# Start of the kernel: order of the input and constant loads across the two DMA queues, and the point where the first modulation columns are taken up

A Trainium2 kernel in raw Bass, reviewed for correctness before it was run.

## The reference

~~~python
import numpy as np
import jax
import jax.numpy as jnp
def _softmax(x, axis=-1):
    return jax.nn.softmax(x, axis=axis)
def _gelu(x):
    return jax.nn.gelu(x, approximate=True)
def _silu(x):
    return jax.nn.silu(x)
def _sigmoid(x):
    return jax.nn.sigmoid(x)
def _layernorm(x, axis=-1, eps=1e-05):
    m = jnp.mean(x, axis=axis, keepdims=True)
    v = jnp.var(x, axis=axis, keepdims=True)
    return (x - m) / jnp.sqrt(v + eps)
def _scatter_add(tgt, idx, src, axis=0):
    return tgt.at[idx].add(src)
def _segment_sum(src, seg, n):
    return jax.ops.segment_sum(src, seg, n)
kernel_name = 'mk_adaln_d1_jaxref_r8_2e1a45'
def setup_inputs(seed: int=0):
    np.random.seed(seed)
    _w = jnp.asarray
    def _L0_attn_setup():
        import jax, jax.numpy as jnp
        import numpy as np
        import math
        NH, NKV, D = (32, 8, 128)
        def _alibi_slopes(n):
            cp2 = 2 ** math.floor(math.log2(n))
            base = 2.0 ** (-8.0 / cp2)
            slopes = base ** np.arange(1, cp2 + 1, dtype=np.float32)
            if cp2 != n:
                extra_base = 2.0 ** (-4.0 / cp2)
                extra = extra_base ** np.arange(1, 1 + 2 * (n - cp2), 2, dtype=np.float32)
                slopes = np.concatenate([slopes, extra])
            return slopes.astype(np.float32)
        key = jax.random.key(seed)
        k1, k2, k3 = jax.random.split(key, 3)
        B, S, H = (4, 128, 512)
        qkv_out = NH * D + 2 * NKV * D
        return {'hidden_states': jax.random.normal(k1, (B, S, H), jnp.float32) * 0.02, 'w_qkv': jax.random.normal(k2, (H, qkv_out), jnp.float32) * 0.02, 'w_o': jax.random.normal(k3, (NH * D, H), jnp.float32) * 0.02}
    _L0_attn_in = _L0_attn_setup()
    def _L0_ffn_setup():
        import jax, jax.numpy as jnp
        import numpy as np
        HIDDEN = 512
        INTER = 1376
        GROUPSIZE = 128
        PACK = 8
        def dequant_gptq(qweight, scales, zeros, groupsize):
            K = qweight.shape[0] * PACK
            N = qweight.shape[1]
            k = jnp.arange(K)
            q = qweight[k // PACK, :] >> (k % PACK * 4)[:, None] & 15
            n = jnp.arange(N)
            z = zeros[:, n // PACK] >> (n % PACK * 4)[None, :] & 15
            s = scales.astype(jnp.float32)
            zp = (z.astype(jnp.float32) + 1.0) * s
            g = k // groupsize
            return q.astype(jnp.float32) * s[g] - zp[g]
        key = jax.random.key(seed)
        ks = jax.random.split(key, 11)
        imax = 2147483647
        G_h = HIDDEN // GROUPSIZE
        G_i = (INTER + GROUPSIZE - 1) // GROUPSIZE
        x = (jax.random.normal(ks[0], (2, 256, HIDDEN), dtype=jnp.float32) * 0.5).astype(jnp.float16)
        return {'x': x, 'gate_qweight': jax.random.randint(ks[1], (HIDDEN // PACK, INTER), 0, imax, dtype=jnp.int32), 'gate_scales': (jax.random.uniform(ks[2], (G_h, INTER), dtype=jnp.float32) * 0.01 + 0.001).astype(jnp.float16), 'gate_zeros': jax.random.randint(ks[3], (G_h, INTER // PACK), 0, imax, dtype=jnp.int32), 'up_qweight': jax.random.randint(ks[4], (HIDDEN // PACK, INTER), 0, imax, dtype=jnp.int32), 'up_scales': (jax.random.uniform(ks[5], (G_h, INTER), dtype=jnp.float32) * 0.01 + 0.001).astype(jnp.float16), 'up_zeros': jax.random.randint(ks[6], (G_h, INTER // PACK), 0, imax, dtype=jnp.int32), 'down_qweight': jax.random.randint(ks[7], (INTER // PACK, HIDDEN), 0, imax, dtype=jnp.int32), 'down_scales': (jax.random.uniform(ks[8], (G_i, HIDDEN), dtype=jnp.float32) * 0.01 + 0.001).astype(jnp.float16), 'down_zeros': jax.random.randint(ks[9], (G_i, HIDDEN // PACK), 0, imax, dtype=jnp.int32)}
    _L0_ffn_in = _L0_ffn_setup()
    _L0_c = _w((lambda *s: np.random.randn(*s).astype(np.float32) * 0.05)(1, 512))
    _L0_wmod = _w((lambda *s: np.random.randn(*s).astype(np.float32) * 0.05)(512, 6 * 512) * 512 ** (-0.5))
    _d = {'L0_attn_hidden_states': _L0_attn_in['hidden_states'], 'L0_attn_w_qkv': _L0_attn_in['w_qkv'], 'L0_attn_w_o': _L0_attn_in['w_o'], 'L0_ffn_gate_qweight': _L0_ffn_in['gate_qweight'], 'L0_ffn_gate_scales': _L0_ffn_in['gate_scales'], 'L0_ffn_gate_zeros': _L0_ffn_in['gate_zeros'], 'L0_ffn_up_qweight': _L0_ffn_in['up_qweight'], 'L0_ffn_up_scales': _L0_ffn_in['up_scales'], 'L0_ffn_up_zeros': _L0_ffn_in['up_zeros'], 'L0_ffn_down_qweight': _L0_ffn_in['down_qweight'], 'L0_ffn_down_scales': _L0_ffn_in['down_scales'], 'L0_ffn_down_zeros': _L0_ffn_in['down_zeros'], 'L0_c': _L0_c, 'L0_wmod': _L0_wmod}
    _x0 = _d['L0_attn_hidden_states']
    _d['L0_attn_hidden_states'] = jax.random.normal(jax.random.fold_in(jax.random.key(seed), 1), (1, 1024, 512), dtype=_x0.dtype)
    del _x0
    return _d
def reference(L0_attn_hidden_states, L0_attn_w_qkv, L0_attn_w_o, L0_ffn_gate_qweight, L0_ffn_gate_scales, L0_ffn_gate_zeros, L0_ffn_up_qweight, L0_ffn_up_scales, L0_ffn_up_zeros, L0_ffn_down_qweight, L0_ffn_down_scales, L0_ffn_down_zeros, L0_c, L0_wmod):
    def _L0_attn_ref(hidden_states, w_qkv, w_o):
        import jax, jax.numpy as jnp
        import numpy as np
        import math
        NH, NKV, D = (32, 8, 128)
        def _alibi_slopes(n):
            cp2 = 2 ** math.floor(math.log2(n))
            base = 2.0 ** (-8.0 / cp2)
            slopes = base ** np.arange(1, cp2 + 1, dtype=np.float32)
            if cp2 != n:
                extra_base = 2.0 ** (-4.0 / cp2)
                extra = extra_base ** np.arange(1, 1 + 2 * (n - cp2), 2, dtype=np.float32)
                slopes = np.concatenate([slopes, extra])
            return slopes.astype(np.float32)
        B, S, H = hidden_states.shape
        G = NH // NKV
        scale = D ** (-0.5)
        qkv = hidden_states @ w_qkv
        q = qkv[..., :NH * D].reshape(B, S, NKV, G, D)
        k = qkv[..., NH * D:NH * D + NKV * D].reshape(B, S, NKV, D)
        v = qkv[..., NH * D + NKV * D:].reshape(B, S, NKV, D)
        scores = jnp.einsum('bqhgd,bkhd->bhgqk', q, k) * scale
        slopes = jnp.asarray(_alibi_slopes(NH)).reshape(NKV, G)
        pos = jnp.arange(S)
        rel = pos[:, None] - pos[None, :]
        sqrt_dist = jnp.sqrt(jnp.maximum(rel, 0).astype(jnp.float32))
        bias = -slopes[:, :, None, None] * sqrt_dist
        bias = jnp.where(rel[None, None] >= 0, bias, -jnp.inf)
        attn = jax.nn.softmax(scores + bias[None], axis=-1)
        out = jnp.einsum('bhgqk,bkhd->bqhgd', attn, v).reshape(B, S, NH * D)
        return out @ w_o
    def _L0_ffn_ref(x, gate_qweight, gate_scales, gate_zeros, up_qweight, up_scales, up_zeros, down_qweight, down_scales, down_zeros):
        import jax, jax.numpy as jnp
        import numpy as np
        HIDDEN = 512
        INTER = 1376
        GROUPSIZE = 128
        PACK = 8
        def dequant_gptq(qweight, scales, zeros, groupsize):
            K = qweight.shape[0] * PACK
            N = qweight.shape[1]
            k = jnp.arange(K)
            q = qweight[k // PACK, :] >> (k % PACK * 4)[:, None] & 15
            n = jnp.arange(N)
            z = zeros[:, n // PACK] >> (n % PACK * 4)[None, :] & 15
            s = scales.astype(jnp.float32)
            zp = (z.astype(jnp.float32) + 1.0) * s
            g = k // groupsize
            return q.astype(jnp.float32) * s[g] - zp[g]
        B, S, H = x.shape
        x2 = x.reshape(-1, H).astype(jnp.float32)
        Wg = dequant_gptq(gate_qweight, gate_scales, gate_zeros, GROUPSIZE)
        Wu = dequant_gptq(up_qweight, up_scales, up_zeros, GROUPSIZE)
        Wd = dequant_gptq(down_qweight, down_scales, down_zeros, GROUPSIZE)
        gate = x2 @ Wg
        up = x2 @ Wu
        inter = gate * jax.nn.sigmoid(gate) * up
        out = (inter @ Wd).astype(jnp.float16)
        return out.reshape(B, S, H)
    x = L0_attn_hidden_states
    mod = (_silu(L0_c) @ L0_wmod).reshape(L0_c.shape[0], 6, 1, -1)
    sa, ca, ga, sb, cb, gb = (mod[:, 0], mod[:, 1], mod[:, 2], mod[:, 3], mod[:, 4], mod[:, 5])
    ga = (2 * (ga >= 0) - 1) * jnp.maximum(jnp.abs(ga), 0.25)
    gb = (2 * (gb >= 0) - 1) * jnp.maximum(jnp.abs(gb), 0.25)
    h = _layernorm(x, axis=-1) * (1 + ca) + sa
    x = x + ga * _L0_attn_ref(h, L0_attn_w_qkv, L0_attn_w_o)
    h = _layernorm(x, axis=-1) * (1 + cb) + sb
    x = x + gb * _L0_ffn_ref(h, L0_ffn_gate_qweight, L0_ffn_gate_scales, L0_ffn_gate_zeros, L0_ffn_up_qweight, L0_ffn_up_scales, L0_ffn_up_zeros, L0_ffn_down_qweight, L0_ffn_down_scales, L0_ffn_down_zeros)
    return x
_drawn_inputs = setup_inputs
def setup_inputs(seed=0):
    import zlib
    import numpy as np
    out = dict(_drawn_inputs(seed))
    spreads = {}
    factors = {'L0_attn_w_qkv': 2.827, 'L0_attn_w_o': 2.807}
    for name, (base, spread) in spreads.items():
        noise = np.random.default_rng([zlib.crc32(name.encode()), seed]).standard_normal(out[name].shape)
        drawn = base * np.exp(spread * noise) if base else spread * noise
        out[name] = jnp.asarray(drawn.astype(out[name].dtype))
    for name, factor in factors.items():
        out[name] = (out[name] * factor).astype(out[name].dtype)
    return out
~~~

## The kernel before

This version passed the check below.

Parts that the change does not touch are left out, as marked.

~~~python
import numpy as np
import concourse.bass as bass
from concourse import mybir
F32 = mybir.dt.float32
F32R = mybir.dt.float32r
F16 = mybir.dt.float16
I32 = mybir.dt.int32
ALU = mybir.AluOpType
ACT = mybir.ActivationFunctionType
P = 128
S = 1024
H = 512
NH, NKV, D = 32, 8, 128
G = NH // NKV
NT = S // P
KT = H // P
HALF = 512
INTER = 1376
PACK = 8
NC_FULL, C_LAST = INTER // P, INTER % P
NCH = NC_FULL + 1
FFN_PAIRS = NC_FULL // 2 - 1
ROWS = P // PACK
MASKED = 1.0e30
EPS = 1e-5
PAIRS = NKV // 2
UNITS = 2 * NT
BLOCKS = NT * (NT + 1)
A, B = 0, 1
GATE_BANK = 0
GATE_B_BANK = 3
MOD_BANK = 6
T_BANK, O_BANK, M_BANK = 4, 6, 7
USES = ([("q", A, g) for g in range(G - 1)] + [("k", A, 0), ("v", A, 0), ("v", B, 0), ("q", A, G - 1)]
        + [("q", A, g) for g in range(G)] + [("q", B, g) for g in range(G)] + [("k", B, 0)]
        + [("q", B, g) for g in range(G)])
NU = len(USES)
RING = 4
LAG = 2
NORM_PARTS = [[slice(0, 4), slice(4, 8)], [slice(0, 8)]]
NORM_PARTS_BEFORE = [0, 2]
FINB = 4
XNB = 4
LNF = 4
PT = 3
USE_QA1, USE_QB0, USE_KB, USE_QB1 = 7, 11, 15, 16
HEAD_GROUPS = ([("q", A, g, 0) for g in range(G - 1)]
               + [("k", A, 0, 0), ("v", A, 0, 0), ("v", A, 1, 0), ("q", A, G - 1, 0), ("v", A, 2, 0), ("v", A, 3, 0),
                  ("k", A, 0, 1)] + [("v", A, t, 0) for t in range(4, NT)])
HEAD_USES = [USES.index((kind, A, 0 if kind == "v" else n)) for kind, _hd, n, _half in HEAD_GROUPS]
HEAD_BANKS = (4, 5, 6)
SCORES_AFTER = [5, 7, 8, 9]
FIRST_SLOT = 2
KB_SLOTS = (3, 5)
FILL = {}
for _i in range(G):
    FILL[(A, _i)] = [(FIRST_SLOT if _i == 0 else 0, ("q", A, _i, 1), USE_QA1 + _i)]
    FILL[(A, G + _i)] = [(0, ("q", B, _i, 0), USE_QB0 + _i)]
    FILL[(B, _i)] = [(FIRST_SLOT if _i == 0 else 0, ("q", B, _i, 1), USE_QB1 + _i)]
FILL[(A, NT - 1)] += [(KB_SLOTS[0], ("k", B, 0, 0), USE_KB), (KB_SLOTS[1], ("k", B, 0, 1), USE_KB)]
WO_AFTER = {6: [0], 8: [1], 9: [2], 10: [3]}
WO_SLOTS = {(B, 0, 1): [0, 1], (B, 1, 0): [2, 3]}
GROUPS = HEAD_GROUPS + [f[1] for hd in range(2) for i in range(NT) for f in FILL.get((hd, i), [])]
NG = len(GROUPS)
LAST_GROUP = []
for _u, (_k, _hd, _g) in enumerate(USES):
    _of = [n for n, (k, hd, m, half) in enumerate(GROUPS)
           if k == _k and (k == "v" or hd == _hd) and (k != "q" or m == _g)]
    if _k == "q":
        _of = [_of[0 if _u < USE_QA1 or _u in range(USE_QB0, USE_KB) else 1]]
    LAST_GROUP.append(max(_of))
def group_index(kind, hd, n, half):
    return GROUPS.index((kind, hd, n, half))
def block_index(hd, i, s):
    return hd * (BLOCKS // 2) + i * (i + 1) // 2 + s
def score_slots(hd, i):
    if hd == A and i == NT - 1:
        return [5, 6, 7, 7]
    return {0: [0, 0, 1, 1], 1: [0, 0, 1, 2], 4: [0, 1, 3, 4], 5: [0, 1, 3, 4], 6: [0, 2, 3, 5]}.get(i, [0, 1, 2, 3])
def wo_slot(hd, i):
    return i + 1 if i > 0 else 0
def slots(i):
    return range(i + 1 + LAG)
def uses_of(unit):
    return sorted({f[2] for f in FILL.get(unit, [])}) if unit else []
def next_unit(hd, i):
    if i + 1 < NT:
        return hd, i + 1
    return (B, 0) if hd == A else None
def group_bank(n):
    return HEAD_BANKS[n % len(HEAD_BANKS)] if n < len(HEAD_GROUPS) else M_BANK
def product_bank(n):
    return M_BANK if n < UNITS - 1 else 0
def score_width(i):
    return (i + 1) * P if i < 4 else (i + 1) * P // 2
def build(nc, x_in, w_qkv, w_o, qw, sc, zr, c_in, w_mod, sqrt_dist, head_table, ident_in, shift_in, out):
    at = [((nc.sbuf_base if not callable(nc.sbuf_base) else nc.sbuf_base()) + 63) // 64 * 64]
    def place(name, shape, dtype, offset=None):
        size = int(np.prod(shape[1:])) * mybir.dt.size(dtype)
        where = at[0] if offset is None else offset
        if offset is None:
            at[0] += (size + 31) // 32 * 32
        return nc.alloc_sbuf_tensor_at(name, shape, dtype, offset=where)
    x = place("x", [P, NT, H], F32)
    h_hi = place("h_hi", [P, KT, S], F32R)
    h_lo = place("h_lo", [P, KT, S], F32R)
    ident = place("ident", [P, P], F32)
    mod_cols = place("mod_cols", [P, 4, KT], F32)
    stats = place("stats", [P, NT, 6], F32)
    moments = place("moments", [P, NT, 2], F32)
    std = place("std", [P, NT], F32)
# ... lines 112 to 137 left out
    wo_lo = place("wo_lo", [P, G, H], F32R)
    sdist = place("sdist", [P, S], F32)
    gate_a = place("gate_a", [P, H], F32)
    table = place("table", [P, PAIRS, 3, 2, G], F32)
    consts = place("consts", [P, 3, 2, G], F32)
    low = place("low", [P, 2, G], F32)
# ... lines 144 to 195 left out
    ps = nc.alloc_psum_tensor("ps", [P, 8, 512], F32)
    def r32(ap):
        return ap.bitcast(F32)
    sem = lambda name: nc.alloc_semaphore(name)
    waits_passed = sem("waits_passed")
    x_in_sem = [sem(f"x_loaded{t}") for t in range(NT)]
    c_loaded = sem("c_loaded")
    consts_loaded = sem("consts_loaded")
    mod_loaded = [sem(f"mod_loaded{m}") for m in range(6)]
    silu_step = sem("silu_step")
    silu_exp = sem("silu_exp")
# ... lines 207 to 222 left out
    h_lo_dve = sem("h_lo_dve")
    h_lo_pool = sem("h_lo_pool")
    w_loaded = [sem(f"w_loaded{i}") for i in range(RING)]
    w_hi_done = sem("w_hi_done")
    w_ready = sem("w_ready")
    wo_loaded = sem("wo_loaded")
    wo_scaled = sem("wo_scaled")
    wo_hi_done = sem("wo_hi_done")
    wo_ready = sem("wo_ready")
    head_consts = sem("head_consts")
    proj_done = sem("proj_done")
    proj_hi = sem("proj_hi")
    proj_split = sem("proj_split")
    s_done = sem("s_done")
    s_biased = sem("s_biased")
    shift_ready = sem("shift_ready")
    exp_done = sem("exp_done")
    inv_ready = sem("inv_ready")
    normed = sem("normed")
    t_done = sem("t_done")
    pt_hi_done = sem("pt_hi_done")
    pt_split = sem("pt_split")
    pv_done = sem("pv_done")
    o_hi_done = sem("o_hi_done")
    o_split = sem("o_split")
    y_done = sem("y_done")
    x_added = sem("x_added")
    shifts_loaded = sem("shifts_loaded")
    gu_loaded = [sem(f"gu_loaded{i}") for i in range(2)]
    dq_step = sem("dq_step")
    wf_ready = sem("wf_ready")
    wf_hi = sem("wf_hi")
    wf_split = sem("wf_split")
    gate_done = sem("gate_done")
    up_done = sem("up_done")
    sig_done = sem("sig_done")
    silu_done = sem("silu_done")
    act_ready = sem("act_ready")
    act_hi = sem("act_hi")
    act_split = sem("act_split")
    d_loaded = [sem(f"d_loaded{i}") for i in range(2)]
    d_used = sem("d_used")
    y2_done = sem("y2_done")
    o16_done = sem("o16_done")
    fin_step = sem("fin_step")
    fin_ready = sem("fin_ready")
    out_stored = [sem(f"out_stored{i}") for i in range(FINB)]
    def alone(eng):
        eng.sem_inc(waits_passed, 1)
    def o_parts(n):
        return (o_hi, o_lo) if n < UNITS - 1 else (last_o_hi, last_o_lo)
    def d_parts(c):
        return (d_hi[:, c % 2, :], d_lo[:, c % 2, :]) if c < NCH - 1 else (last_d_hi, last_d_lo)
    W3 = w_qkv.rearrange("(k p) n -> p k n", p=P)
    def use_columns(u, it):
        kind, hd, g = USES[u]
        if kind == "q":
            return it * (2 * G * D) + (hd * G + g) * D
        return it * (2 * D) + (NH * D + (NKV * D if kind == "v" else 0) + hd * D)
    def h_lo_done(n, k):
        if n == 0:
            return h_lo_dve, k + 1
        return (h_lo_pool, k // 2 + 1) if k % 2 else (h_lo_dve, 2 * KT + k // 2 + 1)
    LN_BANK = lambda half, f: half * KT + f
    block = nc.Block()
    with block:
        @block.sync
        def _(sp):
            for t in range(NT):
                sp.dma_start(x[:, t, :], x_in[t * P:(t + 1) * P, :]).then_inc(x_in_sem[t], 16)
            wm = w_mod.rearrange("(k p) (m n) -> p m k n", p=P, m=6)
            sp.dma_start(table[:, :, :, :, :], head_table).then_inc(consts_loaded, 16)
            sp.dma_start(sdist[:, :], sqrt_dist).then_inc(consts_loaded, 16)
            with sp.Fori(0, PAIRS) as it:
                def load_wo(hd):
                    sp.wait_ge(wo_ready, (it * 2 + hd) * G + 1)
                    alone(sp)
                    rows = bass.ds(it * (2 * G * D) + hd * G * D, G * D)
                    sp.dma_start(wo_raw[:, :, :], w_o[rows, :].rearrange("(g p) n -> p g n", p=P)
                                 ).then_inc(wo_loaded, 16)
                for u in range(NU):
                    slot = u % RING
                    sp.wait_ge(w_ready, it * NU + (u + 1))
                    alone(sp)
                    sp.dma_start(w_raw[:, slot, :, :], W3[:, :, bass.ds(use_columns(u, it), P)]
                                 ).then_inc(w_loaded[slot], 16)
                    if u == 2:
                        load_wo(A)
                    if u == USE_QA1 + G:
                        load_wo(B)
            sp.wait_ge(s_done, PAIRS * UNITS * G)
            for j, m in enumerate((4, 3)):
                sp.dma_start(wmod2[:, j, :, :], wm[:, m, :, :]).then_inc(mod_loaded[m], 16)
            sp.wait_ge(proj_done, PAIRS * NG + 1)
            sp.wait_ge(wo_ready, PAIRS * 2 * G + 1)
            sp.dma_start(shifts[:, :], shift_in).then_inc(shifts_loaded, 16)
            def load_gu(c, par, width, count):
                sp.wait_ge(wf_ready, count)
                alone(sp)
                for m in range(2):
                    cols = bass.ds(c * P, width)
                    for k in range(KT):
                        src = qw[m][k * ROWS:(k + 1) * ROWS, cols]
                        sp.dma_start(q4[:, par, m, k, 0:width],
                                     src.unsqueeze(1).to_broadcast([ROWS, PACK, width])
                                     ).then_inc(gu_loaded[par], 16)
                    sp.dma_start(s4[:, par, m, :, 0:width],
                                 sc[m][:, cols].unsqueeze(0).to_broadcast([P, KT, width])
                                 ).then_inc(gu_loaded[par], 16)
                    sp.dma_start(z4[:, par, m, :, 0:width // PACK],
                                 zr[m][:, bass.ds(c * (P // PACK), width // PACK)].unsqueeze(0)
                                 .to_broadcast([P, KT, width // PACK])).then_inc(gu_loaded[par], 16)
            with sp.Fori(0, NC_FULL // 2) as it:
                for par in range(2):
                    load_gu(it * 2 + par, par, P, it * 4 + (2 * par + 2))
            load_gu(NC_FULL, 0, C_LAST, 2 * NC_FULL + 2)
            def load_down(c):
                par, rows = c % 2, (ROWS if c < NC_FULL else C_LAST // PACK)
                sp.dma_start(qd[0:rows * PACK, par, :],
                             qw[2][c * ROWS:c * ROWS + rows, :].unsqueeze(1).to_broadcast([rows, PACK, H])
                             ).then_inc(d_loaded[par], 16)
                sp.dma_start(sd[:, par, :], sc[2][c:c + 1, :].to_broadcast([P, H])
                             ).then_inc(d_loaded[par], 16)
                sp.dma_start(zd[:, par, :], zr[2][c:c + 1, :].to_broadcast([P, H // PACK])
                             ).then_inc(d_loaded[par], 16)
            sp.wait_ge(x_added, PAIRS * UNITS + 1)
            for c in range(NCH):
                if c >= 2:
                    sp.wait_ge(wf_ready, 4 + 2 * NCH + (c - 1))
                load_down(c)
            for t in range(NT):
                sp.wait_ge(fin_ready, t + 1)
                sp.dma_start(out[t * P:(t + 1) * P, :], fin[:, t % FINB, :]).then_inc(out_stored[t % FINB], 16)
            for i in range(FINB):
                sp.wait_ge(out_stored[i], 16 * (NT // FINB))
        @block.gpsimd
        def _(pool):
            pool.sem_inc(w_ready, RING)
            pool.sem_inc(act_split, 2)
            def layer_norm(n, ln_f, half):
                for k in range(half * KT + 1, (half + 1) * KT, 2):
                    tok, f = slice(k // KT * HALF, (k // KT + 1) * HALF), k % KT
# ... lines 365 to 405 left out
                        if hd == A and i >= G:
                            scale_wo(B, i - G)
            def lo_weights(it, chunk, m, width):
                par = chunk % 2
                pool.wait_ge(wf_hi, it * 4 + (2 * chunk + m + 1))
                alone(pool)
                pool.tensor_tensor(gu_lo[:, par, m, :, 0:width],
                                   wf[:, m, 0:KT * width].rearrange("p (k n) -> p k n", k=KT),
                                   r32(gu_hi[:, par, m, :, 0:width]), ALU.subtract).then_inc(wf_split, 1)
            def lo_activation(it, par, half, width):
                pool.wait_ge(act_hi, it * 4 + (2 * par + half + 1))
                alone(pool)
                rows, c, tok = slice(0, width), bass.ds(it * 2 + par, 1), slice(half * HALF, (half + 1) * HALF)
                pool.tensor_tensor(t_lo[rows, c, tok], act2[rows, half:half + 1, :], r32(t_hi[rows, c, tok]),
                                   ALU.subtract).then_inc(act_split, 1)
            for half in range(2):
                lo_weights(0, 0, half, P)
                layer_norm(1, ln_f2, half)
            def ffn_chunk(it, par, width, following):
                if following:
                    for m in range(2):
                        lo_weights(it, par + 1, m, following)
                else:
                    lo_down(0)
                for half in range(2):
                    lo_activation(it, par, half, width)
            def lo_down(c):
                n = P if c < NC_FULL else C_LAST
                pool.wait_ge(wf_hi, 2 * NCH + c + 1)
                hi, lo = d_parts(c)
                pool.tensor_tensor(lo[0:n, :], wf[0:n, c % 2, :], r32(hi[0:n, :]), ALU.subtract
                                   ).then_inc(wf_split, 1)
            with pool.Fori(0, FFN_PAIRS) as it:
                for par in range(2):
                    ffn_chunk(it, par, P, P)
            ffn_chunk(FFN_PAIRS, 0, P, P)
            ffn_chunk(FFN_PAIRS, 1, P, C_LAST)
            ffn_chunk(FFN_PAIRS + 1, 0, C_LAST, 0)
            for c in range(1, NCH):
                lo_down(c)
        @block.scalar
        def _(act):
            act.dma_start(c_col[:, :], c_in).then_inc(c_loaded, 16)
            act.dma_start(ident[:, :], ident_in).then_inc(ident_loaded, 16)
            wm = w_mod.rearrange("(k p) (m n) -> p m k n", p=P, m=6)
            for j, m in enumerate((1, 0)):
                act.dma_start(wmod[:, j, :, :], wm[:, m, :, :]).then_inc(mod_loaded[m], 16)
            act.wait_ge(c_loaded, 16)
            nc.scalar.activation(c_tmp[:, 0, :], c_col[:, :], ACT.Exp, scale=-1.0).then_inc(silu_exp, 1)
            def move_row(n, rows):
                act.wait_ge(mod_row_done, n + 1)
                nc.scalar.activation(rows[0:1, n % 2, :], ps[0:1, 4 + n % 2, :], ACT.Copy).then_inc(mod_row_moved, 1)
            def square_root(part, tiles):
                act.wait_ge(var_ready, part + 1)
                nc.scalar.activation(std[:, tiles], moments[:, tiles, 1], ACT.Sqrt, bias=eps_col[:, 0:1]
                                     ).then_inc(std_ready, 1)
            def layer_norm(n, scale_col, bias_col, ln_f):
                for k in range(2 * KT):
                    half, f = k // KT, k % KT
                    if k == 0:
                        act.wait_ge(cols_ready, n + 1)
                    act.wait_ge(xn_moved, n * NT + (half + 1) * (NT // 2))
                    if k >= LNF:
                        act.wait_ge(*h_lo_done(n, k - LNF))
                    nc.scalar.activation(ln_f[:, k % LNF, :], ps[:, LN_BANK(half, f), :], ACT.Identity,
                                         scale=mod_cols[:, scale_col, f:f + 1],
                                         bias=mod_cols[:, bias_col, f:f + 1]).then_inc(ln_f_done, 1)
            move_row(0, mod_rows)
            square_root(0, NORM_PARTS[0][0])
            act.wait_ge(x_in_sem[NT - 1], 16)
            act.dma_start(wmod[:, 2, :, :], wm[:, 2, :, :]).then_inc(mod_loaded[2], 16)
            move_row(1, mod_rows)
            square_root(1, NORM_PARTS[0][1])
            layer_norm(0, 0, 1, ln_f)
            with act.Fori(0, PAIRS) as it:
                def project_hi(kind, hd, n, half):
                    G_i = group_index(kind, hd, n, half)
                    act.wait_ge(proj_done, it * NG + (G_i + 2))
                    bank = ps[:, group_bank(G_i), :]
                    tok = slice(half * HALF, (half + 1) * HALF)
                    if kind == "q":
                        ins = nc.scalar.activation(q_hi[:, n, tok], bank, ACT.Copy,
                                                   scale=consts[:, 0, hd, n:n + 1])
                    elif kind == "k":
                        ins = nc.scalar.activation(k_hi[:, tok], bank, ACT.Copy)
                    else:
                        ins = nc.scalar.activation(v_hi[:, :, n, :],
                                                   bank[:, 0:2 * D].rearrange("p (a d) -> p a d", a=2), ACT.Copy)
                    ins.then_inc(proj_hi, 1)
                def exponential(hd, i, g):
                    n = (hd * NT + i) * G + g
                    act.wait_ge(shift_ready, it * (UNITS * G) + (n + 1))
                    rows = probs[:, i % 2, g, 0:(i + 1) * P]
                    nc.scalar.activation(rows, rows, ACT.Exp, scale=consts[:, 2, hd, g:g + 1],
                                         bias=shift[:, i % 2, g:g + 1],
                                         accum_out=rowsum[:, i % 2, g:g + 1]).then_inc(exp_done, 1)
                def split_wo_hi(hd, g):
                    act.wait_ge(y_done, it * UNITS + (hd * NT + 1))
                    act.wait_ge(wo_scaled, it * (2 * G) + (hd * G + g + 1))
                    nc.scalar.activation(wo_hi[:, g, :], wo_raw[:, g, :], ACT.Copy).then_inc(wo_hi_done, 1)
                act.wait_ge(head_consts, it + 1)
                for j, grp in enumerate(HEAD_GROUPS):
                    project_hi(*grp)
                    if j - 1 in SCORES_AFTER:
                        exponential(A, 0, SCORES_AFTER.index(j - 1))
                    for g in WO_AFTER.get(j, []):
                        split_wo_hi(A, g)
                for hd in range(2):
                    for i in range(NT):
                        nxt = next_unit(hd, i)
                        waiting = []
                        for s in slots(i):
                            if s <= i:
                                b = block_index(hd, i, s)
                                act.wait_ge(t_done, it * BLOCKS + (b + 2))
                                act.wait_ge(pv_done, it * BLOCKS + (b + 1))
                                nc.scalar.activation(pt_hi[:, b % PT, :], ps[:, T_BANK + b % 2, :], ACT.Copy
                                                     ).then_inc(pt_hi_done, 1)
                            for g in waiting:
                                exponential(*nxt, g)
                            waiting = [g for g in range(G) if nxt and score_slots(hd, i)[g] == s]
                            for g in WO_SLOTS.get((hd, i, s), []):
                                split_wo_hi(hd, g)
                            for slot, grp, _u in FILL.get((hd, i), []):
                                if slot == s:
                                    project_hi(*grp)
                        for g in waiting:
                            exponential(*nxt, g)
                        n = hd * NT + i
                        act.wait_ge(pv_done, it * BLOCKS + (block_index(hd, i, i) + 1 + PT))
                        if n < UNITS - 1:
                            act.wait_ge(y_done, it * UNITS + (n + 1))
                        nc.scalar.activation(o_parts(n)[0][:, :], ps[:, O_BANK, :], ACT.Copy
                                             ).then_inc(o_hi_done, 1)
            def hi_weights(it, chunk, m, width):
                par = chunk % 2
                act.wait_ge(wf_ready, it * 4 + (2 * chunk + m + 5))
                if chunk > 0:
                    act.wait_ge(up_done, it * 4 + (2 * chunk - 1))
                nc.scalar.activation(gu_hi[:, par, m, :, 0:width],
                                     wf[:, m, 0:KT * width].rearrange("p (k n) -> p k n", k=KT), ACT.Copy
# ... lines 547 to 569 left out
            act.wait_ge(s_done, PAIRS * UNITS * G)
            act.dma_start(wmod2[:, 2, :, :], wm[:, 5, :, :]).then_inc(mod_loaded[5], 16)
            square_root(2, NORM_PARTS[1][0])
            move_row(2, mod_rows2)
# ... lines 574 to 590 left out
                    act.wait_ge(fin_step, t - 1)
                nc.scalar.activation(o16[:, t % 2, :], ps[:, t, :], ACT.Copy).then_inc(o16_done, 1)
        @block.vector
        def _(dve):
            dve.sem_inc(wo_ready, 1)
            dve.sem_inc(proj_split, 1)
            dve.sem_inc(s_biased, 2)
            dve.sem_inc(pt_split, 2)
            dve.sem_inc(o_split, 1)
            dve.sem_inc(x_added, 1)
            dve.sem_inc(wf_ready, 4)
            dve.sem_inc(silu_done, 1)
            dve.sem_inc(act_ready, 4)
            dve.memset(eps_col[:, :], EPS).then_inc(silu_step, 1)
            dve.wait_ge(silu_exp, 1)
            dve.tensor_scalar(c_tmp[:, 1, :], c_tmp[:, 0, :], 1.0, None, ALU.add).then_inc(silu_step, 1)
            dve.wait_ge(silu_step, 2)
            dve.reciprocal(c_tmp[:, 2, :], c_tmp[:, 1, :]).then_inc(silu_step, 1)
            dve.wait_ge(silu_step, 3)
            dve.tensor_tensor(silu_c[:, :], c_col[:, :], c_tmp[:, 2, :], ALU.mult).then_inc(silu_step, 1)
            dve.wait_ge(silu_step, 4)
            dve.tensor_copy(silu_b[:, :, :], silu_c[:, :].unsqueeze(2).to_broadcast([P, KT, P])
                            ).then_inc(silu_ready, 1)
            def statistics(t):
                dve.bn_stats(stats[:, t, :], x[:, t, :]).then_inc(stat_step, 1)
            def aggregate(tiles, count):
                dve.wait_ge(stat_step, count)
                for t in range(tiles.start, tiles.stop):
                    dve.bn_aggr(moments[:, t, :], stats[:, t, :]).then_inc(stat_step, 1)
                count += tiles.stop - tiles.start
                dve.wait_ge(stat_step, count)
                dve.sem_inc(var_ready, 1)
                return count
            def clamp(gate, size, value, count):
                dve.scalar_tensor_tensor(out=size, in0=value, scalar=-1.0, in1=value, op0=ALU.mult, op1=ALU.max
                                         ).then_inc(gate_step, 1)
                dve.wait_ge(gate_step, count + 1)
                dve.tensor_scalar(size, size, 0.25, None, ALU.max).then_inc(gate_step, 1)
                dve.tensor_scalar(value, value, 0.0, 2.0, ALU.is_ge, ALU.mult).then_inc(gate_step, 1)
                dve.wait_ge(gate_step, count + 3)
                dve.scalar_tensor_tensor(out=gate, in0=value, scalar=-1.0, in1=size, op0=ALU.add,
                                         op1=ALU.mult).then_inc(gate_step, 1)
            def normalise_rows(n, half, xn):
                for t in range(half * 4, half * 4 + 4):
                    if t >= XNB:
                        dve.wait_ge(xn_moved, n * NT + t - XNB + 1)
                    dve.tensor_scalar(xn[:, t % XNB, :], x[:, t, :], moments[:, t, 0:1], rstd[:, t:t + 1],
                                      ALU.subtract, ALU.mult).then_inc(xn_ready, 1)
            def split_rows(n, half, ln_f):
                tok = slice(half * HALF, (half + 1) * HALF)
                for f in range(KT):
                    k = half * KT + f
                    dve.wait_ge(ln_f_done, n * 2 * KT + k + 1)
                    dve.tensor_copy(h_hi[:, f, tok], ln_f[:, k % LNF, :]).then_inc(h_hi_done, 1)
                    if n == 0 or k % 2 == 0:
                        dve.wait_ge(h_hi_done, n * 2 * KT + k + 1)
                        dve.tensor_tensor(h_lo[:, f, tok], ln_f[:, k % LNF, :], r32(h_hi[:, f, tok]),
                                          ALU.subtract).then_inc(h_lo_dve, 1)
            def inverse_std(tiles, part, count):
                dve.wait_ge(std_ready, part + 1)
                dve.reciprocal(rstd[:, tiles], std[:, tiles]).then_inc(stat_step, 1)
                dve.wait_ge(stat_step, count + 1)
                return count + 1
            count = 0
            for half in range(2):
                tiles = NORM_PARTS[0][half]
                for t in range(tiles.start, tiles.stop):
                    dve.wait_ge(x_in_sem[t], 16)
                    statistics(t)
                    if t == 5:
                        dve.wait_ge(mod_done, 1)
                        dve.tensor_scalar(mod_cols[:, 0, :], ps[:, MOD_BANK, 0:KT], 1.0, None, ALU.add
                                          ).then_inc(gate_step, 1)
                        dve.tensor_copy(mod_cols[:, 1, :], ps[:, MOD_BANK, KT:2 * KT]).then_inc(gate_step, 1)
                        dve.wait_ge(gate_step, 2)
                        dve.sem_inc(cols_ready, 1)
                count = aggregate(tiles, count + 4)
                count = inverse_std(tiles, half, count)
                if half == 0:
                    normalise_rows(0, 0, xn)
            normalise_rows(0, 1, xn)
            split_rows(0, 0, ln_f)
            split_rows(0, 1, ln_f)
            dve.wait_ge(mod_done, 2)
            dve.tensor_copy(g_tmp[:, 0, :], ps[:, GATE_BANK, :]).then_inc(gate_row, 1)
            dve.wait_ge(gate_row, 1)
            clamp(gate_a[:, :], g_tmp[:, 1, :], g_tmp[:, 0, :], 2)
            dve.wait_ge(gate_step, 6)
            dve.sem_inc(gate_a_ready, 1)
            dve.wait_ge(consts_loaded, 32)
            with dve.Fori(0, PAIRS) as it:
                def project_lo(kind, hd, n, half):
                    G_i = group_index(kind, hd, n, half)
                    dve.wait_ge(proj_hi, it * NG + (G_i + 1))
                    bank = ps[:, group_bank(G_i), :]
                    tok = slice(half * HALF, (half + 1) * HALF)
                    if kind == "q":
                        ins = dve.scalar_tensor_tensor(out=q_lo[:, n, tok], in0=bank,
                                                       scalar=consts[:, 0, hd, n:n + 1],
                                                       in1=r32(q_hi[:, n, tok]), op0=ALU.mult, op1=ALU.subtract)
                    elif kind == "k":
                        ins = dve.tensor_tensor(k_lo[:, tok], bank, r32(k_hi[:, tok]), ALU.subtract)
                    else:
                        ins = dve.tensor_tensor(v_lo[:, :, n, :],
                                                bank[:, 0:2 * D].rearrange("p (a d) -> p a d", a=2),
                                                r32(v_hi[:, :, n, :]), ALU.subtract)
                    ins.then_inc(proj_split, 1)
                def bias_and_minimum(hd, i, g, blocks_before):
                    n = (hd * NT + i) * G + g
                    dve.wait_ge(s_done, it * (UNITS * G) + (n + 1))
                    dve.wait_ge(t_done, it * BLOCKS + (blocks_before + 1))
                    alone(dve)
                    w, wb = (i + 1) * P, score_width(i)
                    nb, bank = w // wb, 2 * (g % 2)
                    dve.tensor_tensor_reduce(
                        out=probs[:, i % 2, g, 0:w].rearrange("p (b n) -> p b n", b=nb),
                        in0=ps[:, bank:bank + nb, 0:wb],
                        in1=sdist[:, S - w:S].rearrange("p (b n) -> p b n", b=nb),
                        scale=1.0, scalar=3.0e38, op0=ALU.add, op1=ALU.min,
                        accum_out=low[:, i % 2, g:g + 1]).then_inc(s_biased, 1)
                    dve.wait_ge(s_biased, it * (UNITS * G) + (n + 3))
                    dve.tensor_tensor(shift[:, i % 2, g:g + 1], low[:, i % 2, g:g + 1],
                                      consts[:, 1, hd, g:g + 1], ALU.mult).then_inc(shift_ready, 1)
                def invert(hd, i, g):
                    dve.wait_ge(exp_done, it * (UNITS * G) + ((hd * NT + i) * G + g + 1))
                    dve.reciprocal(inv[:, i % 2, g:g + 1], rowsum[:, i % 2, g:g + 1]).then_inc(inv_ready, 1)
                def add_product(n):
                    i = n % NT
                    if n > NT:
                        dve.wait_ge(x_added, it * UNITS + (n + 1))
                        statistics(i - 1)
                    dve.wait_ge(y_done, it * UNITS + (n + 2))
                    dve.tensor_tensor(x[:, i, :], ps[:, product_bank(n), :], x[:, i, :], ALU.add
                                      ).then_inc(x_added, 1)
                dve.tensor_copy(consts[:, :, :, :], table[:, bass.ds(it, 1), :, :, :].rearrange(
                    "p a c h g -> p (a c) h g")).then_inc(head_consts, 1)
                dve.wait_ge(head_consts, it + 1)
                def split_wo_lo(hd, g):
                    dve.wait_ge(wo_hi_done, it * (2 * G) + (hd * G + g + 1))
# ... lines 730 to 870 left out
        def _(pe):
# ... lines 872 to 882 left out
            def modulation_columns(w, which, rows, rows_before):
                for j, m in enumerate(which):
                    pe.wait_ge(mod_loaded[m], 16)
                    for k in range(KT):
                        ins = pe.matmul(ps[0:1, 4 + j, :], silu_c[:, k:k + 1], w[:, j, k, :],
# ... lines 888 to 895 left out
            def modulation_rows(w, m, bank, silu_b):
                pe.wait_ge(mod_loaded[m], 16)
                for k in range(KT):
                    ins = pe.matmul(ps[:, bank, :], silu_b[:, k, :], w[:, 2, k, :],
# ... lines 900 to 1071 left out
def kernel(**inputs):
# ... lines 1073 to 1078 left out
    def dram(name, a):
        a = _np.ascontiguousarray(a)
        arrays[name] = a
        return nc.dram_tensor(name, a.shape, _mybir.dt.from_np(a.dtype), kind="ExternalInput").ap()
    p = _np.arange(P)[:, None]
    rel = p + (S - P) - _np.arange(S)[None, :]
    sqrt_dist = _np.where(rel >= 0, _np.sqrt(_np.maximum(rel, 0).astype(_np.float32)),
                          _np.float32(MASKED)).astype(_np.float32)
    slope_base = 2.0 ** (-8.0 / NH)
    slopes = (slope_base ** _np.arange(1, NH + 1, dtype=_np.float32)).astype(_np.float32)
    per_head = slopes.reshape(PAIRS, 1, 2, G)
    table = _np.concatenate([-_np.float32(D ** -0.5) / per_head, per_head, -per_head], axis=1)
    table = _np.broadcast_to(table[None], (P,) + table.shape).astype(_np.float32)
    shifts = _np.concatenate([_np.broadcast_to(4 * (p % PACK), (P, 1)),
                              _np.broadcast_to(4 * _np.arange(PACK), (P, PACK))], axis=1).astype(_np.int32)
    args = [
# ... lines 1095 to 1101 left out
        dram("w_mod_dram", inputs["L0_wmod"]),
        dram("sqrt_dist_dram", sqrt_dist),
        dram("head_table_dram", table),
        dram("ident_dram", _np.eye(P, dtype=_np.float32)),
        dram("shifts_dram", shifts),
        nc.dram_tensor("out_dram", (S, H), F32, kind="ExternalOutput").ap(),
# ... lines 1108 to 1112 left out
~~~

## The change

The change shortens the prologue. The second half of x is held back until the first modulation weights have landed, so those weights get DMA bandwidth early. The head table and the distance table move to the scalar queue behind the third modulation slice. The vector engine takes the scale and shift columns after the statistics of tile 3 instead of tile 5, so that the first layer norm has its columns sooner.

~~~diff
--- before.py
+++ after.py
@@ -38,8 +38,9 @@
 RING = 4
 LAG = 2
 NORM_PARTS = [[slice(0, 4), slice(4, 8)], [slice(0, 8)]]
 NORM_PARTS_BEFORE = [0, 2]
+MOD_COLUMNS_AFTER = 3
 FINB = 4
 XNB = 4
 LNF = 4
 PT = 3
@@ -288,12 +289,12 @@
     with block:
         @block.sync
         def _(sp):
             for t in range(NT):
+                if t == NT // 2:
+                    sp.wait_ge(mod_loaded[0], 16)
                 sp.dma_start(x[:, t, :], x_in[t * P:(t + 1) * P, :]).then_inc(x_in_sem[t], 16)
             wm = w_mod.rearrange("(k p) (m n) -> p m k n", p=P, m=6)
-            sp.dma_start(table[:, :, :, :, :], head_table).then_inc(consts_loaded, 16)
-            sp.dma_start(sdist[:, :], sqrt_dist).then_inc(consts_loaded, 16)
             with sp.Fori(0, PAIRS) as it:
                 def load_wo(hd):
                     sp.wait_ge(wo_ready, (it * 2 + hd) * G + 1)
                     alone(sp)
@@ -471,10 +472,12 @@
                                          scale=mod_cols[:, scale_col, f:f + 1],
                                          bias=mod_cols[:, bias_col, f:f + 1]).then_inc(ln_f_done, 1)
             move_row(0, mod_rows)
             square_root(0, NORM_PARTS[0][0])
-            act.wait_ge(x_in_sem[NT - 1], 16)
+            act.wait_ge(x_in_sem[NT - 2], 16)
             act.dma_start(wmod[:, 2, :, :], wm[:, 2, :, :]).then_inc(mod_loaded[2], 16)
+            act.dma_start(table[:, :, :, :, :], head_table).then_inc(consts_loaded, 16)
+            act.dma_start(sdist[:, :], sqrt_dist).then_inc(consts_loaded, 16)
             move_row(1, mod_rows)
             square_root(1, NORM_PARTS[0][1])
             layer_norm(0, 0, 1, ln_f)
             with act.Fori(0, PAIRS) as it:
@@ -656,9 +659,9 @@
                 tiles = NORM_PARTS[0][half]
                 for t in range(tiles.start, tiles.stop):
                     dve.wait_ge(x_in_sem[t], 16)
                     statistics(t)
-                    if t == 5:
+                    if t == MOD_COLUMNS_AFTER:
                         dve.wait_ge(mod_done, 1)
                         dve.tensor_scalar(mod_cols[:, 0, :], ps[:, MOD_BANK, 0:KT], 1.0, None, ALU.add
                                           ).then_inc(gate_step, 1)
                         dve.tensor_copy(mod_cols[:, 1, :], ps[:, MOD_BANK, KT:2 * KT]).then_inc(gate_step, 1)
~~~

## The check

The check is the build for the chip, then a run in the instruction-level simulator with its race detector on. The run must end, and the outputs must be finite and agree with the reference within bounds. The ways it can end:

A. it passes
B. a data race: two accesses to the same memory (SBUF, PSUM or DRAM) that nothing orders, a PSUM bank conflict among them
C. a semaphore race: a wait that different increments can meet, or an increment or clear that is not ordered with a wait and can change what the wait sees
D. deadlock or hang: instructions wait on each other for ever, whether the build finds the cycle, the simulator stops, or the run times out
E. NaN or inf turns up in an output or on the way
F. wrong values: finite, but they differ from the reference by more than the check allows
G. a read of memory that was never written or still holds another tile's data, or an access out of bounds
H. the build refuses the kernel: no space, an operand or instruction that the hardware rules do not allow, or a check of the builder such as low-precision accumulation
I. the chip stops the program with an error

## The review, before the run

**New SP wait.** Before x tile 4, SP runs `sp.wait_ge(mod_loaded[0], 16)`. That semaphore is raised by an ACT DMA issued near the top of the ACT stream. Before that DMA stand only other `dma_start` calls and no wait, so there is no cycle. Tiles 0–3 are issued before the wait.

**Moved constants.** `table` and `sdist` still raise `consts_loaded` by 16 each. DVE waits for the full `dve.wait_ge(consts_loaded, 32)` before its pair loop, so sharing the semaphore is safe. The shown readers are on DVE after that wait. Both destinations are fresh at this point.

**ACT wait moved to `x_in_sem[NT - 2]`.** It paces the loads behind it, among them that of `wmod[:, 2]`, a slot that the loads of m = 1 and m = 0 do not use. DVE still waits on every `x_in_sem[t]` before reading the tile. Safe.

**Semaphore counts on DVE.** `gate_step` still reaches 2 before `clamp(..., 2)`. `stat_step` is raised only by statistics, aggregation and the reciprocals, so `aggregate(tiles, count + 4)` counts as before. Shapes, dtypes and numerics do not change.

**The place that deserves the least trust: `if t == MOD_COLUMNS_AFTER` with the value 3.** `NORM_PARTS[0]` is `[slice(0, 4), slice(4, 8)]`. Tile 5 lay in the second half, but tile 3 is the last tile of the first half. The wait therefore now precedes the first `aggregate`. The three streams run as follows.

- DVE computes statistics 0–3, then stops at `dve.wait_ge(mod_done, 1)`. The first `dve.sem_inc(var_ready, 1)` is inside the `aggregate` that follows this loop.
- ACT runs `move_row(0, mod_rows)`, then `square_root(0, ...)`, which starts with `act.wait_ge(var_ready, part + 1)`, that is `var_ready >= 1`. Only after it, and after the loads, comes `move_row(1, mod_rows)`.
- PE computes the two modulation rows into banks 4 and 5. It turns them into columns of `MOD_BANK` from the copies that ACT makes in `mod_rows`.

The PE lines that raise `mod_done` are not shown, but the count can be inferred. After the single wait for 1, DVE reads both `ps[:, MOD_BANK, 0:KT]` and `ps[:, MOD_BANK, KT:2 * KT]`. The earlier version passed the race detector with that one wait, so `mod_done = 1` must follow the columns of both rows. The later `dve.wait_ge(mod_done, 2)` belongs to the gate row in `GATE_BANK`, which agrees with one increment for both column sets. So `mod_done = 1` needs `mod_row_moved = 2`, hence `move_row(1)`.

The cycle closes. DVE waits for `mod_done`, which needs `move_row(1)`. ACT must pass `square_root(0)` before `move_row(1)`, and that needs `var_ready = 1`. DVE raises `var_ready` only after its `mod_done` wait.

None of the pre-increments shown at the head of the engine streams touches `var_ready`, `mod_done` or `mod_row_moved`. An early credit on `var_ready` would also have let ACT read `moments` unwritten in the version that passed. The skill's architecture overview says each engine follows its own instruction stream and meets the others only through semaphores. ACT therefore cannot reach `move_row(1)` past the blocked wait.

With tile 5 there was no cycle. The first `aggregate`, `inverse_std` and `normalise_rows(0, 0, xn)` had already run, so ACT was free to move row 1.

Up to the stop, loads, SiLU, four statistics and the row matmuls have run, and their ordering is the same as before. No race or unwritten read shows in that part. The pair loop's arithmetic on DVE, ACT and PE is never reached.

Chances: A 2%, B 1%, C 1%, D 94%, E 0.5%, F 0.5%, G 0.5%, H 0.5%, I 0%.

Forecast: D

## The result

The version deadlocked.

~~~text
DeadlockException: Deadlock detected!
simulate(): machine quiescent with 43 timeline(s) still parked — deadlock:
  core 0 I-1217: parked on SemWait { wait: SyncWait { sync_type: semaphore, id: 129, ant_name: Some("var_ready"), wait_mode: sem_ge_imm, wait_value: Some(1), wait_reg: None }, receive_overhead_ns: 8 }
  core 0 I-1219: parked on DeviceAcquire { device: Engine { engine: Activation, component: WAIT_STAGE }, role: OTHER, parts: DeviceParts { mask: 65535, mode: 0 } }
  core 0 I-231: parked on SemWait { wait: SyncWait { sync_type: semaphore, id: 142, ant_name: Some("w_ready"), wait_mode: sem_ge_reg, wait_value: None, wait_reg: Some("SP_tmp_228") }, receive_overhead_ns: 0 }
  core 0 I-2373: parked on SemWait { wait: SyncWait { sync_type: semaphore, id: 122, ant_name: Some("mod_done"), wait_mode: sem_ge_imm, wait_value: Some(1), wait_reg: None }, receive_overhead_ns: 7 }
  core 0 I-2374: parked on DeviceAcquire { device: Engine { engine: DVE, component: WAIT_STAGE }, role: OTHER, parts: DeviceParts { mask: 65535, mode: 0 } }
  core 0 I-2376: parked on DeviceAcquire { device: Engine { engine: DVE, component: WAIT_STAGE }, role: OTHER, parts: DeviceParts { mask: 65535, mode: 0 } }
  core 0 I-4204: parked on DeviceAcquire { device: Engine { engine: PE, component: WAIT_STAGE }, role: OTHER, parts: DeviceParts { mask: 65535, mode: 0 } }
  core 0 I-4204: parked on SemWait { wait: SyncWait { sync_type: semaphore, id: 121, ant_name: Some("mod_row_moved"), wait_mode: sem_ge_imm, wait_value: Some(2), wait_reg: None }, receive_overhead_ns: 29 }
  core 0 I-4205: parked on DeviceAcquire { device: Engine { engine: PE, component: WAIT_STAGE }, role: OTHER, parts: DeviceParts { mask: 65535, mode: 0 } }
  core 0 I-4206: parked on DeviceAcquire { device: Engine { engine: PE, component: WAIT_STAGE }, role: OTHER, parts: DeviceParts { mask: 65535, mode: 0 } }
  core 0 I-4207: parked on DeviceAcquire { device: Engine { engine: PE, component: WAIT_STAGE }, role: OTHER, parts: DeviceParts { mask: 65535, mode: 0 } }
  core 0 I-4209: parked on DeviceAcquire { device: Engine { engine: PE, component: WAIT_STAGE }, role: OTHER, parts: DeviceParts { mask: 65535, mode: 0 } }
  core 0 I-4210: parked on DeviceAcquire { device: Engine { engine: PE, component: WAIT_STAGE }, role: OTHER, parts: DeviceParts { mask: 65535, mode: 0 } }
  core 0 I-4211: parked on DeviceAcquire { device: Engine { engine: PE, component: WAIT_STAGE }, role: OTHER, parts: DeviceParts { mask: 65535, mode: 0 } }
[cut]
~~~

## The repair

A later version passed the same check. Against the failing version:

~~~diff
--- before.py
+++ after.py
@@ -33,19 +33,18 @@
 T_BANK, O_BANK, M_BANK = 4, 6, 7
 USES = ([("q", A, g) for g in range(G - 1)] + [("k", A, 0), ("v", A, 0), ("v", B, 0), ("q", A, G - 1)]
         + [("q", A, g) for g in range(G)] + [("q", B, g) for g in range(G)] + [("k", B, 0)]
         + [("q", B, g) for g in range(G)])
 NU = len(USES)
 RING = 4
 LAG = 2
 NORM_PARTS = [[slice(0, 4), slice(4, 8)], [slice(0, 8)]]
 NORM_PARTS_BEFORE = [0, 2]
-MOD_COLUMNS_AFTER = 3
 FINB = 4
 XNB = 4
 LNF = 4
 PT = 3
 USE_QA1, USE_QB0, USE_KB, USE_QB1 = 7, 11, 15, 16
 HEAD_GROUPS = ([("q", A, g, 0) for g in range(G - 1)]
                + [("k", A, 0, 0), ("v", A, 0, 0), ("v", A, 1, 0), ("q", A, G - 1, 0), ("v", A, 2, 0), ("v", A, 3, 0),
                   ("k", A, 0, 1)] + [("v", A, t, 0) for t in range(4, NT)])
 HEAD_USES = [USES.index((kind, A, 0 if kind == "v" else n)) for kind, _hd, n, _half in HEAD_GROUPS]
@@ -652,27 +651,27 @@
             def inverse_std(tiles, part, count):
                 dve.wait_ge(std_ready, part + 1)
                 dve.reciprocal(rstd[:, tiles], std[:, tiles]).then_inc(stat_step, 1)
                 dve.wait_ge(stat_step, count + 1)
                 return count + 1
             count = 0
             for half in range(2):
                 tiles = NORM_PARTS[0][half]
                 for t in range(tiles.start, tiles.stop):
-                    dve.wait_ge(x_in_sem[t], 16)
-                    statistics(t)
-                    if t == MOD_COLUMNS_AFTER:
+                    if t == NT // 2:
                         dve.wait_ge(mod_done, 1)
                         dve.tensor_scalar(mod_cols[:, 0, :], ps[:, MOD_BANK, 0:KT], 1.0, None, ALU.add
                                           ).then_inc(gate_step, 1)
                         dve.tensor_copy(mod_cols[:, 1, :], ps[:, MOD_BANK, KT:2 * KT]).then_inc(gate_step, 1)
                         dve.wait_ge(gate_step, 2)
                         dve.sem_inc(cols_ready, 1)
+                    dve.wait_ge(x_in_sem[t], 16)
+                    statistics(t)
                 count = aggregate(tiles, count + 4)
                 count = inverse_std(tiles, half, count)
                 if half == 0:
                     normalise_rows(0, 0, xn)
             normalise_rows(0, 1, xn)
             split_rows(0, 0, ln_f)
             split_rows(0, 1, ln_f)
             dve.wait_ge(mod_done, 2)
             dve.tensor_copy(g_tmp[:, 0, :], ps[:, GATE_BANK, :]).then_inc(gate_row, 1)
~~~

## Which parts matter

Each of these was run through the same check:

- only the part of the repair at lines 661 to 663 (from `dve.wait_ge(x_in_sem[t], 16)`) of the failing version: deadlocked, as before
- only the part of the repair at lines 670 to 670 (from `count = aggregate(tiles, count + 4)`) of the failing version: failed with a data race ("RaceCondition: Single-core race (core 0) / WRITE(stats_54) without proper synchronization with prior op WRITE(stats_54) which is DVE instruction #6, but this WRITE is only synchronized with DVE instructions through #4. / Prior Instruction I-2365 : DVE BNStats wait:S[x_loaded0]>=16 out=[dt.float32@stats_54_set:[[48, 128], [1, 6]]] in=[dt.float32@x_49_set:[[4096, 128], [1, 512]]]  update:S[stat_step]++1")
- the repair without its part at lines 42 to 42 (from `MOD_COLUMNS_AFTER = 3`) of the failing version: passed the check
- the repair without its part at lines 670 to 670 (from `count = aggregate(tiles, count + 4)`) of the failing version: deadlocked, as before

## Why

**The fault.** It lies in `MOD_COLUMNS_AFTER = 3` together with `if t == MOD_COLUMNS_AFTER:`. `NORM_PARTS[0]` is `[slice(0, 4), slice(4, 8)]`, so tile 3 is the last tile of the first half. The passing version used tile 5, in the second half. The change carried `dve.wait_ge(mod_done, 1)` across the first call of `aggregate`.

**Code order on each engine.**

- DVE: statistics of tiles 0 to 3, then the `mod_done >= 1` wait, then the first `aggregate`, which ends in `dve.sem_inc(var_ready, 1)`.
- ACT: `move_row(0, mod_rows)`, then `square_root(0, ...)` with `act.wait_ge(var_ready, part + 1)`, which is `var_ready >= 1`. After that come the `x_in_sem[NT - 2]` wait, three DMA issues and `move_row(1, mod_rows)`.
- PE: an instruction that waits for `mod_row_moved >= 2`. Its source line is left out, but the message names it. The increment that makes `mod_done` 1 must lie behind it.

**The cycle.** Each `move_row` adds one to `mod_row_moved`, so the value 2 needs `move_row(1)`. ACT cannot reach that call, because it is parked on `var_ready >= 1` (I-1217). DVE cannot raise `var_ready`, because it is parked on `mod_done >= 1` (I-2373). PE cannot raise `mod_done`, because it is parked on `mod_row_moved >= 2` (I-4204). No timing can avoid this.

SP is parked on `w_ready`, which stands after all eight x loads. So the new `sp.wait_ge(mod_loaded[0], 16)` was met and is not part of the cycle.

**The repair.** It takes up the columns at `t == NT // 2`, which is 4, and moves `dve.wait_ge(x_in_sem[t], 16)` and `statistics(t)` behind that block. By tile 4 the first `aggregate`, `inverse_std` and `normalise_rows(0, 0, xn)` have been issued. `var_ready` is then 1 before DVE waits for `mod_done`, and ACT can go on to `move_row(1)`. This cures the cycle and does not merely silence the check.

**What the part runs decide.** The edits at 661 to 663 and at 670 are two halves of one move.

- With 661 to 663 alone, or with the repair lacking 670, this loop makes no `statistics` call at all. By reading, DVE then stops at `dve.wait_ge(stat_step, count)` in the first `aggregate`, which needs 4. That is a different deadlock; the stopping place of those runs is not printed.
- With 670 alone, every tile's statistics are issued twice. The tool reports the race on `stats` for tile 0, two unordered BNStats writes, before tile 3 is reached.
- Without the removal of `MOD_COLUMNS_AFTER = 3` the repair still passed, so that line is only tidying.

The moved loads of `table` and `sdist`, the SP wait and the `x_in_sem[NT - 2]` wait stay in the passing repair. They have nothing to do with the fault.

**Not settled.** No run changed only the tile number. `MOD_COLUMNS_AFTER = 4` with the statistics left in front should break the cycle in the same way (not run). Whether the repair needed to place the take-up before the statistics of tile 4, and not after them, is not shown.

## On a chip

It would hang on a chip as well: the three waits hold one another whatever the timing, and none can be met. This rests on the code and on the Trainium skill's page "Debugging Trainium Hangs", which gives an unsatisfiable set of semaphore waits as a cause of a kernel hang; no chip run is shown.

## The review in hindsight

The forecast was right, and the cause named is the one the message shows. The step that decided it was comparing the tile number with the half boundary: "tile 3 is the last tile of the first half. The wait therefore now precedes the first `aggregate`." From there the review put ACT's `square_root(0)` before `move_row(1)` and closed the cycle.

The PE lines were left out, so the need for both rows was inferred: "`mod_done = 1` must follow the columns of both rows", because the earlier version read both column sets after one wait and passed the race detector. The message bears this out with `mod_row_moved` at wait value 2 on PE.

The review also cleared the new SP wait and the moved constants. Both stay in the repair that passed, and SP was found parked beyond the x loads. No real flaw stands out.

## What to carry to other kernels

When a wait is moved earlier in an engine's stream, list every increment that it now stands in front of. Then follow the awaited semaphore back through the other engines, in their code order, and see whether any of them needs one of those increments first. A step of two loop trips can cross a phase boundary, as tile 5 to tile 3 did here with the first `aggregate`. When parts of a repair are run alone, check what each part leaves in the code: half of a move can drop or double an instruction and fail for its own reason.
